# A change to a kernel

A Trainium2 kernel in raw Bass. Each change is traced through the code before it is run; then its result is given, and at the end why.

## The inputs

From the reference program:

~~~python
kernel_name = 'mk_seq_preln_d1_jaxref_r4_fe9ed5'
_drawn_inputs = setup_inputs
def setup_inputs(seed: int=0):
    np.random.seed(seed)
    _w = jnp.asarray
    def _L0_attn_setup():
        import jax, jax.numpy as jnp
        import numpy as np
        MODEL_DIM = 256
        NUM_HEADS = 16
        HEAD_DIM = MODEL_DIM // NUM_HEADS
        WINDOW_SIZE = 64
        BATCH = 1
        SEQ_LEN = 1024
        def local_causal_bias(seq_len, window_size, dtype):
            i = jnp.arange(seq_len)[:, None]
            j = jnp.arange(seq_len)[None, :]
            allowed = (j <= i) & (j > i - window_size)
            neg_inf = jnp.array(-jnp.inf, dtype=dtype)
            return jnp.where(allowed, jnp.array(0.0, dtype=dtype), neg_inf)
        key = jax.random.key(seed)
        k_h, k_q, k_k, k_v, k_o = jax.random.split(key, 5)
        s = 1.0 / np.sqrt(MODEL_DIM)
        hidden = jax.random.normal(k_h, (BATCH, SEQ_LEN, MODEL_DIM), dtype=jnp.float32)
        Wq = jax.random.normal(k_q, (MODEL_DIM, MODEL_DIM), dtype=jnp.float32) * s
        Wk = jax.random.normal(k_k, (MODEL_DIM, MODEL_DIM), dtype=jnp.float32) * s
        Wv = jax.random.normal(k_v, (MODEL_DIM, MODEL_DIM), dtype=jnp.float32) * s
        Wo = jax.random.normal(k_o, (MODEL_DIM, MODEL_DIM), dtype=jnp.float32) * s
        return {'hidden': hidden, 'Wq': Wq, 'Wk': Wk, 'Wv': Wv, 'Wo': Wo}
    _L0_attn_in = _L0_attn_setup()
    def _L0_ffn_setup():
        import jax, jax.numpy as jnp
        import numpy as np
        EPS = 1e-05
        def _quantize(W):
            gamma = jnp.mean(jnp.abs(W))
            return jnp.clip(jnp.round(W / (gamma + EPS)), -1.0, 1.0)
        key = jax.random.key(seed)
        k_x, k_w1, k_b1, k_w2, k_b2 = jax.random.split(key, 5)
        n_embd = 256
        d_ff = 4 * n_embd
        B, S = (4, 1024)
        bound1 = 1.0 / np.sqrt(n_embd)
        bound2 = 1.0 / np.sqrt(d_ff)
        x = jax.random.normal(k_x, (B, S, n_embd), dtype=jnp.float32)
        W1 = jax.random.uniform(k_w1, (d_ff, n_embd), jnp.float32, -bound1, bound1)
        b1 = jax.random.uniform(k_b1, (d_ff,), jnp.float32, -bound1, bound1)
        W2 = jax.random.uniform(k_w2, (n_embd, d_ff), jnp.float32, -bound2, bound2)
        b2 = jax.random.uniform(k_b2, (n_embd,), jnp.float32, -bound2, bound2)
        return {'x': x, 'W1': W1, 'b1': b1, 'W2': W2, 'b2': b2}
    _L0_ffn_in = _L0_ffn_setup()
    _d = {'L0_attn_hidden': _L0_attn_in['hidden'], 'L0_attn_Wq': _L0_attn_in['Wq'], 'L0_attn_Wk': _L0_attn_in['Wk'], 'L0_attn_Wv': _L0_attn_in['Wv'], 'L0_attn_Wo': _L0_attn_in['Wo'], 'L0_ffn_W1': _L0_ffn_in['W1'], 'L0_ffn_b1': _L0_ffn_in['b1'], 'L0_ffn_W2': _L0_ffn_in['W2'], 'L0_ffn_b2': _L0_ffn_in['b2']}
    _x0 = _d['L0_attn_hidden']
    _d['L0_attn_hidden'] = jax.random.normal(jax.random.fold_in(jax.random.key(seed), 1), (4, 2048, 256), dtype=_x0.dtype)
    del _x0
    return _d
def setup_inputs(seed=0):
    import zlib
    import numpy as np
    out = dict(_drawn_inputs(seed))
    spreads = {}
    factors = {'L0_ffn_b1': 22.137, 'L0_ffn_b2': 64.0}
    for name, (base, spread) in spreads.items():
        noise = np.random.default_rng([zlib.crc32(name.encode()), seed]).standard_normal(out[name].shape)
        drawn = base * np.exp(spread * noise) if base else spread * noise
        out[name] = jnp.asarray(drawn.astype(out[name].dtype))
    for name, factor in factors.items():
        out[name] = (out[name] * factor).astype(out[name].dtype)
    return out
~~~

## The kernel

This version passes the check below. Parts that the changes do not touch are left out, as marked.

~~~python
import concourse.bass as bass
from concourse import mybir
from contextlib import ExitStack
TOK, D, F = 8192, 256, 1024
CH = 512
NCH = TOK // CH
PER_BATCH = 2048 // CH
NQ = NCH * 16
NEG = -1e30
BIG = 61440.0
NX = 6
PARTS = ((0, 0), (1, 0), (0, 1))
WS = 256.0
V_LATE = 10
A_T, A_Q, A_K, A_V = (1, 2), (5, 14), (6, 15), (10, 13)
A_STATS, A_RSTD, A_NORM = (-24, -14), -12, (-7, -6)
N_STATS, N_RSTD, N_NORM = ((-20, 1, 11), (-11, 2, 17)), (-11, 3, 21), ((-11, 7, 23), (-11, 9, 22))
Q_DMA, K_DMA, V_DMA, A_CARRY = (7, 20), (15, 22), 17, 1
C_WO, C_STATS, C_RSTD = (8, 11), (10, 14), (12, 16)
C_T, C_F, C_Y = (12, 17), (14, 20), (18, 25)
OUT_DMA, X_DMA = (23, 29), 36
X_LATE = (2, 8, 17, 25)
PV_LAG, O_ADD, O_SPLIT = 8, 9, 15
R_INV, R_PARK, R_WIDEN, R_MUL = 9, 10, 11, 13
L_MAX, L_EXP, L_TURN, L_PART = 0, 1, 2, 3
NP = 3
W_WO, K_MASK = (-9, -4), (7, 11)
V_CLEAR = (5, 7, 9, 11, 15, 18, 22, 26)
W_ABS, W_TERNARY, W_FOLD = (-8, -8, 1, 3), (6, 8, 10, 12, 14, 16, 18, 20), (15, 16, 17, 18, 19, 20)
SLOTS = range(-44, NQ + 48)
def chunk_at(n, pos, first):
    c, r = divmod(n - pos, 16)
    c += first
    return c if r == 0 and 0 <= c < NCH else None
def stage_a(n, pos):
    return chunk_at(n, pos, 1)
def norm_at(n, pos, front):
    c = stage_a(n, pos)
    return 1 + front.index(n) if n in front else c if c == 0 or c and c > len(front) else None
def v_at(n, t):
    c = stage_a(n, A_V[t])
    return c if t else 1 if n == V_LATE else None if c == 1 else c
def spread(n, pos, soonest):
    c = stage_a(n, pos)
    return 0 if n == soonest - 16 else c or None
def stage_c(n, pos):
    return chunk_at(n, pos, -1)
def pair_at(n, lag):
    h, r = divmod(n - lag, 8)
    return divmod(h, 2) if r == 0 and 0 <= h < 2 * NCH else None
def group_at(n, lag):
    g, r = divmod(n - lag, 4)
    return g if r == 0 and 0 <= g < 4 * NCH else None
def values_at(n, lag):
    return 0 if n == lag + 2 else group_at(n, lag) or None
def _turns():
    pos = {("C", "wo0"): C_WO[0], ("C", "wo1"): C_WO[1]}
    for h in range(2):
        pos["C", f"t{h}"] = C_T[h]
        pos["C", f"y{h}"] = C_Y[h]
        for f in range(4):
# ... lines 62 to 67 left out
    for slot, _, _, stage, c, name in sorted(order):
        nxt = nxt + 1 if slot >= W_FOLD[5] + 2 else (nxt + 1) % 2
        bank = 4 + nxt % 4
        if stage == "A" and c == 0 and name < 6:
            bank = name - 2 if name >= 2 else name + 2
        turn[stage, c, name] = bank, holder.get(bank)
# ... lines 74 to 77 left out
TURN, USE, SPLIT = _turns()
def build(nc, x_d, wq_d, wk_d, wv_d, wo_d, w1_d, b1_d, w2_d, b2_d, identf_d, maskf_d, smask_d, kmask_d, out_d):
    f32, f16, b16 = mybir.dt.float32, mybir.dt.float16, mybir.dt.bfloat16
    ALU, ACT, AX = mybir.AluOpType, mybir.ActivationFunctionType, mybir.AxisListType
    x_t = x_d.rearrange("b s d -> (b s) d").rearrange("(c t p) d -> c p t d", p=128, t=4)
    out_t = out_d.rearrange("b s d -> (b s) d").rearrange("(c t p) d -> c p t d", p=128, t=4)
    with ExitStack() as ctx:
        def sb(name, shape, dt):
            return ctx.enter_context(nc.sbuf_tensor(name, shape, dt))
        def sem(name):
            return ctx.enter_context(nc.semaphore(name))
# ... lines 89 to 117 left out
        rstdC = [sb(f"rstdC{i}", [128, 2], f32) for i in range(2)]
        qst = [sb(f"qs{t}", [128, 2, CH], f16) for t in range(2)]
        kst = [[sb(f"kst{b}{t}", [128, 2, 64 + CH], f16) for t in range(2)] for b in range(2)]
        qbd = [sb(f"qbd{t}", [128, 2, 4, 128, 4], f16) for t in range(2)]
        qm = sb("qm", [128, 2, 4, 128, 4], f16)
        ks = [sb(f"k{g}", [128, 1 + g // 2, 64 + CH], f16) for g in range(4)]
        kw = [sb(f"kw{g}", [128, 16, 96], f16) for g in range(2)]
        vd = sb("vd", [128, 4, 2, 4, 16, 4], f16)
        vb = [sb(f"vb{i}", [128, 4, 4, 2, 4, 16, 4], f16) for i in range(3)]
# ... lines 127 to 131 left out
        rturn = [sb(f"rturn{t}", [128, 2, 32], f32) for t in range(2)]
        rwide = [sb(f"rwide{t}", [128, CH], f32) for t in range(2)]
        th = [sb(f"th{i}", [128, 1600], f16) for i in range(2)]
        tl = [sb(f"tl{i}", [128, 1600], f16) for i in range(2)]
        osum = sb("osum", [128, 2, CH], f32)
        ohalf = sb("ohalf", [64, CH], f32)
        oT = [sb(f"oT{p}", [128, 2, CH], f16) for p in "hl"]
        hT = [sb(f"hT{p}", [128, 8, CH // 2], f16) for p in "hl"]
        gpart = sb("gpart", [128, 2, 2], f32)
        gsum = sb("gsum", [128, 2], f32)
        thr = sb("thr", [128, 2], f32)
        nthr = sb("nthr", [128, 2], f32)
        parked = [nc.dram_tensor(f"parked{t}", (2, 128, 32), f32, kind="Internal").ap() for t in range(2)]
        banks = [ctx.enter_context(nc.psum_tensor(f"ps{i}", [128, 512], f32)) for i in range(8)]
        sbank, pvbank, cbank = banks[0:3], banks[3], banks[6:8]
        d_x = [sem(f"d_x{i}") for i in range(NX)]
        d_xb, d_id, d_m, d_b = sem("d_xb"), sem("d_id"), sem("d_m"), sem("d_b")
        d_w = {n: sem(f"d_w{n}") for n in "qkvo12"}
        d_q = [sem(f"d_q{t}") for t in range(2)]
        d_k = [sem(f"d_k{g}") for g in range(4)]
        d_v = [sem(f"d_v{b}") for b in range(3)]
        d_out = [sem(f"d_out{i}") for i in range(2)]
        d_p, d_r = ([sem(f"{n}{t}") for t in range(2)] for n in ("d_p", "d_r"))
        s_sc, s_pv, s_a, s_c = sem("s_sc"), sem("s_pv"), sem("s_a"), sem("s_c")
        s_wp, s_tp, s_gt, s_fp = sem("s_wp"), sem("s_tp"), sem("s_gt"), sem("s_fp")
        s_mx, s_rd, s_rt, s_on, s_tr = sem("s_mx"), sem("s_rd"), sem("s_rt"), sem("s_on"), sem("s_tr")
        s_alo, s_cdv, s_osum = sem("s_alo"), sem("s_cdv"), sem("s_osum")
        s_stA, s_agA, s_mvA, s_xnA = sem("s_stA"), sem("s_agA"), sem("s_mvA"), sem("s_xnA")
        s_stC, s_agC, s_mvC, s_xnC = sem("s_stC"), sem("s_agC"), sem("s_mvC"), sem("s_xnC")
        s_const, s_wlo, s_fc = sem("s_const"), sem("s_wlo"), sem("s_fc")
        s_xn0 = sem("s_xn0")
        s_gs, s_thr, s_tb, s_td = sem("s_gs"), sem("s_thr"), sem("s_tb"), sem("s_td")
        s_fe = sem("s_fe")
        s_ex, s_ahi, s_chi = sem("s_ex"), sem("s_ahi"), sem("s_chi")
        s_oc, s_whi, s_abs, s_mask = sem("s_oc"), sem("s_whi"), sem("s_abs"), sem("s_mask")
        s_lo, s_powA, s_rsA, s_powC, s_rsC = (
            sem("s_lo"), sem("s_powA"), sem("s_rsA"), sem("s_powC"), sem("s_rsC"))
        s_car, s_oh, s_ol, s_hp = sem("s_car"), sem("s_oh"), sem("s_ol"), sem("s_hp")
        d_s, d_km, s_zk, s_zm, s_kw = sem("d_s"), sem("d_km"), sem("s_zk"), sem("s_zm"), sem("s_kw")
        s_bz, s_bh, s_bias, s_zq, s_zv = sem("s_bz"), sem("s_bh"), sem("s_bias"), sem("s_zq"), sem("s_zv")
        nat = {n: xs[2 + i // 2][:, 2 * (i % 2):2 * (i % 2) + 2, :] for i, n in enumerate("qkvo")}
        n1, n2 = (vb[2][:, 2 * i:2 * i + 2].rearrange("p m a b c d e -> p (m a b c d e)").bitcast(f32) for i in range(2))
        junk = [osum[:, i, :].bitcast(f16) for i in range(2)]
        n1, n2 = n1.rearrange("p (a b) -> p a b", b=256), n2.rearrange("p (a b) -> p a b", b=1024)
        smask, kmask = pr[0][:, 0:256].bitcast(f16), oT[1][:, 1, 0:96]
        bt = (hT[0][:, :, :].rearrange("p a b -> p (a b)").bitcast(f32), hT[1][:, 0:2, :].rearrange("p a b -> p (a b)").bitcast(f32))
        below = hT[1][:, 4:8, :].rearrange("p a b -> p (a b)").bitcast(f32)
        def by_four(bank):
            return bank[:, :].rearrange("p (b q) -> p q b", b=4)
        def a_bank(c, w):
            return banks[TURN["A", c, w - 8 * c][0]]
        def c_bank(c, name):
            return banks[TURN["C", c, name][0]]
        def place_k(e, c, t):
            e.wait_ge(s_alo, 8 * c + 4 + 4 * t)
            if c >= 1:
                e.wait_ge(s_car, 2 * (c - 1) + t + 1)
            else:
                e.wait_ge(s_zk, 2)
            for g in (2 * t, 2 * t + 1):
                if c >= 1:
                    e.wait_ge(s_sc, 16 * (c - 1) + 4 * g + 4)
                if c == 1 and t == 0:
                    e.wait_ge(s_kw, g + 1)
                w, src = 64 + CH, kst[c % 2][t][:, :, :].tensor
                row = 64 * (g % 2) * 2 * w
                if t:
                    e.dma_start(ks[g][:, :, :].rearrange("p m n -> p (m n)"),
                                bass.AP(tensor=src, offset=row, ap=[[2 * w, 64], [0, 2], [1, 2 * w]])).then_inc(d_k[g], 16)
                else:
                    e.dma_start(ks[g][:, 0, :], bass.AP(tensor=src, offset=row, ap=[[2 * w, 64], [0, 2], [1, w]])
                                ).then_inc(d_k[g], 16)
                    e.dma_start(bass.AP(tensor=kw[g][:, :, :].tensor, offset=0, ap=[[2 * 1536, 64], [1, 1536]]),
                                bass.AP(tensor=src, offset=row + w, ap=[[2 * w, 64], [32, 16], [1, 96]])).then_inc(d_k[g], 16)
        def place_q(e, c, t, parts=(0, 1, 2)):
            if c >= 1:
                e.wait_ge(s_sc, 16 * (c - 1) + 8 * t + 8)
            else:
                e.wait_ge(s_zq, 1)
            for i in parts:
                to, v = ((qbd[t], 0), (qm, 0), (qbd[t], 1))[i]
                if to is qm and (t == 1 or c == 0):
                    continue
                if to is qm and c == 1:
                    e.wait_ge(s_zm, 1)
                e.wait_ge((s_ahi, s_alo)[v], 8 * c + 3 + 4 * t)
                for h in range(4):
                    e.dma_start(bass.AP(tensor=to[:, :, :, :, :].tensor, offset=(32 * h + v) * 4096 + 128 * h,
                                        ap=[[2 * 4096, 16], [512, 8], [1, 128]]),
                                qst[t][32 * h:32 * h + 32, v, :]).then_inc(d_q[t], 16)
        def queries_placed(c, t):
            return 16 * (8 * (c + 1) + (0 if t else 4 * c))
        NKD = (2, 1)
        block = ctx.enter_context(nc.Block())
        @block.sync
        def _(e):
            def place_v(c, m):
                b = c % 3
                e.wait_ge(s_alo, 8 * c + 6)
                e.wait_ge(s_zv, min(c, 2) + 1)
                if c >= 3:
                    e.wait_ge(s_pv, 4 * (c - 1))
                for h in range(4):
                    src = vd[32 * m:32 * m + 32, :, :, h].rearrange("p t v d g -> p (t v) (d g)")
                    dst = vb[b][32 * h:32 * h + 32, m, :, :, h].rearrange("p t v d g -> p (t v) (d g)")
                    e.dma_start(dst, src).then_inc(d_v[b], 16)
            e.dma_start(xs[0][:, 0:2, :], x_t[0][:, 0:2, :]).then_inc(d_x[0], 16)
            e.dma_start(identf[:, :], identf_d).then_inc(d_id, 16)
            e.dma_start(kmask, kmask_d).then_inc(d_km, 16)
            e.dma_start(smask, smask_d).then_inc(d_s, 16)
            for t in range(2):
                e.dma_start(nat["q"][:, t, :], wq_d[128 * t:128 * t + 128].rearrange("(g r) d -> r g d", g=2)
                            ).then_inc(d_w["q"], 16)
            for n, d in (("k", wk_d), ("v", wv_d)):
                e.dma_start(nat[n], d.rearrange("(t p) d -> p t d", p=128)).then_inc(d_w[n], 16)
            e.dma_start(pr[1][:, :], maskf_d).then_inc(d_m, 16)
            e.wait_ge(s_bz, 1)
            for r in (0, 32):
                e.dma_start(bt[0][r:r + 1, :], b1_d.rearrange("(a n) -> a n", a=1)).then_inc(d_b, 16)
                e.dma_start(bt[1][r:r + 1, :], b2_d.rearrange("(a n) -> a n", a=1)).then_inc(d_b, 16)
            e.dma_start(n1, w1_d.rearrange("(t p) d -> p t d", p=128)).then_inc(d_w["1"], 16)
            e.dma_start(n2, w2_d.rearrange("(t p) f -> p t f", p=128)).then_inc(d_w["2"], 16)
            for n in SLOTS:
                for t in range(2):
                    c = spread(n, Q_DMA[t], A_Q[t] + 2)
                    if c is not None:
                        place_q(e, c, t, (0, 1, 2) if c or t else (0,))
                    c = spread(n, K_DMA[t], A_K[t] + 2)
                    if c is not None:
                        place_k(e, c, t)
                c = spread(n, V_DMA, 17)
                if c is not None:
                    for m in range(4):
                        place_v(c, m)
        @block.gpsimd
        def _(e):
            def clear_keys_and_queries():
                e.memset(bt[0][:, :], 0.0)
                e.memset(bt[1][:, :], 0.0).then_inc(s_bz, 1)
                for t in range(2):
                    ins = e.memset(kst[0][t][:, :, 0:64], 0.0)
                ins.then_inc(s_zk, 1)
                for t in range(2):
                    ins = e.memset(qbd[t][:, :, :, :, :].rearrange("p g a j b -> p (g a j b)").bitcast(f32), 0.0)
                ins.then_inc(s_zq, 1)
            def mask_queries():
                e.wait_ge(d_s, 16)
                e.tensor_copy(qm[:, :, :, :, :].rearrange("p g a j b -> p (g a) (j b)").bitcast(f32),
                              pr[0][:, 0:256].unsqueeze(1).to_broadcast([128, 8, 256])).then_inc(s_zm, 1)
            def clear_keys():
                for g in range(2):
                    ins = e.memset(kw[g][:, :, :].rearrange("p a b -> p (a b)").bitcast(f32), 0.0)
                ins.then_inc(s_zk, 1)
            def mask_keys(g):
                e.wait_ge(d_km, 16)
                e.wait_ge(s_sc, 4 * g + 4)
                e.tensor_copy(kw[g][:, :, :], kmask.unsqueeze(1).to_broadcast([128, 16, 96])).then_inc(s_kw, 1)
            def carry(c):
                for t in range(2):
                    e.wait_ge(s_alo, 8 * (c - 1) + 4 + 4 * t)
                    if c >= 2:
                        for g in (2 * t, 2 * t + 1):
                            e.wait_ge(d_k[g], 16 * NKD[g // 2] * (c - 1))
                    e.tensor_copy(kst[c % 2][t][:, :, 0:64], kst[1 - c % 2][t][:, :, CH:]).then_inc(s_car, 1)
            def clear_values(b, m):
                ins = e.memset(vb[b][:, m].rearrange("p a b c d e -> p (a b c d e)").bitcast(f32), 0.0)
                if m == 3:
                    ins.then_inc(s_zv, 1)
            def biases():
                e.wait_ge(d_b, 64)
                e.tensor_copy(bp[:, 0:F], bt[0][:, :])
                e.tensor_copy(bp[:, F:], bt[1][:, :]).then_inc(s_bh, 1)
            def fold_consts():
                e.wait_ge(d_id, 16)
                last = identf[:, 127:128].to_broadcast([128, 128])
                e.tensor_scalar(fold[0][:, :], last, -1.0, None, ALU.mult)
                e.tensor_tensor(fold[1][:, :], identf[:, :], last, ALU.subtract)
                e.tensor_copy(identh[:, :], identf[:, :])
                e.memset(fold[2][:, :], 0.0)
                e.memset(fold[3][:, :], 0.0)
                e.memset(xnC[:, :, D - 1:D], 1.0 + 2.0 ** -12).then_inc(s_fc, 1)
                e.wait_ge(s_fc, 1)
                e.memset(fold[2][0:1, 127:128], 1.0)
                e.memset(fold[3][32:33, 127:128], 4096.0).then_inc(s_fc, 1)
            def bias_low():
                e.wait_ge(s_bh, 1)
                e.tensor_tensor(bp[32:64, 0:F], bt[0][32:64, :], bp[32:64, 0:F], ALU.subtract)
                e.tensor_tensor(bp[32:64, F:], bt[1][32:64, :], bp[32:64, F:], ALU.subtract).then_inc(s_bias, 1)
            def rstd_a(c):
                m = c % 2
                e.wait_ge(s_mvA, c + 1)
                if c >= 2:
                    e.wait_ge(s_xnA, 2 * c - 2)
                e.tensor_tensor(rstdA[m][:, :], veA[:, :], mhalf[:, :], ALU.pow).then_inc(s_powA, 1)
                e.wait_ge(s_powA, c + 1)
                e.tensor_tensor(shiftA[m][:, :], meanA[:, :], rstdA[m][:, :], ALU.mult).then_inc(s_rsA, 1)
            def rstd_c(h):
                m = h % 2
                e.wait_ge(s_mvC, h + 1)
                if h >= 2:
                    e.wait_ge(s_xnC, h - 1)
                e.tensor_tensor(rstdC[m][:, :], veC[:, :], mhalf[:, 0:2], ALU.pow).then_inc(s_powC, 1)
                e.wait_ge(s_powC, h + 1)
                e.tensor_tensor(shiftC[m][:, :], meanC[:, :], rstdC[m][:, :], ALU.mult).then_inc(s_rsC, 1)
            def o_norm(c, t):
                e.wait_ge(d_r[t], 16 * (c + 1))
                e.wait_ge(s_osum, 4 * c + 2 * t + 2)
                e.tensor_tensor(osum[:, t, :], osum[:, t, :], rwide[t][:, :], ALU.mult).then_inc(s_on, 1)
            def o_split(c, t):
                e.wait_ge(s_on, 2 * c + t + 1)
                if c >= 1:
                    e.wait_ge(s_c, USE[c - 1, "wo1"] + 1)
                e.tensor_copy(oT[0][:, t, :], osum[:, t, :]).then_inc(s_oh, 1)
                e.wait_ge(s_oh, 2 * c + t + 1)
                e.tensor_tensor(oT[1][:, t, :], osum[:, t, :], oT[0][:, t, :], ALU.subtract).then_inc(s_ol, 1)
            def second_norm(u):
                for t in (2 * u, 2 * u + 1):
                    ins = e.tensor_scalar(xnA[:, t, :], xs[1][:, t, :], rstdA[1][:, t:t + 1], shiftA[1][:, t:t + 1],
                                          ALU.mult, ALU.add)
                ins.then_inc(s_xnA, 1)
            def c_norm(c, u):
                h = 2 * c + u
                e.wait_ge(s_rsC, h + 1)
                if h >= 1:
                    e.wait_ge(s_c, USE[(h - 1) // 2, f"t{(h - 1) % 2}"] + 1)
                for t in range(2):
                    ins = e.tensor_scalar(xnC[:, t, 0:D - 1], xs[c % NX][:, 2 * u + t, 0:D - 1], rstdC[u][:, t:t + 1],
                                          shiftC[u][:, t:t + 1], ALU.mult, ALU.add)
                ins.then_inc(s_xnC, 1)
            def low(n):
                g = n // 4
                o = slice(384 * (n % 4), 384 * (n % 4) + 384)
                e.wait_ge(s_tr, n + 1)
                if g >= 2:
                    e.wait_ge(s_pv, g - 1)
                e.tensor_copy(th[g % 2][:, o], pt[n % 3][:, :]).then_inc(s_hp, 1)
                e.wait_ge(s_hp, n + 1)
                e.tensor_tensor(tl[g % 2][:, o], pt[n % 3][:, :], th[g % 2][:, o], ALU.subtract).then_inc(s_lo, 1)
            for n in SLOTS:
                if n == SLOTS[0]:
                    clear_keys_and_queries()
                    e.wait_ge(s_const, 1)
                if n == -16:
                    e.wait_ge(s_xnA, 2)
                    e.wait_ge(s_xn0, 1)
                    mask_queries()
                    clear_keys()
                if n == N_RSTD[0] + 1:
                    for m in range(4):
                        clear_values(0, m)
                if n in K_MASK:
                    mask_keys(K_MASK.index(n))
                if n == 0:
                    biases()
                    fold_consts()
                    e.wait_ge(s_fc, 2)
                    bias_low()
                    e.wait_ge(s_bias, 1)
                for h in range(2):
                    c = stage_c(n, C_RSTD[h])
                    if c is not None:
                        rstd_c(2 * c + h)
                        c_norm(c, h)
                c = norm_at(n, A_RSTD, N_RSTD)
                if c is not None:
                    rstd_a(c)
                if c == 1:
                    e.wait_ge(s_rsA, 2)
                    e.wait_ge(s_a, 2)
                    second_norm(0)
                    second_norm(1)
                c = stage_a(n, A_CARRY)
                if c is not None and c >= 1:
                    carry(c)
                if n in V_CLEAR:
                    b, m = divmod(V_CLEAR.index(n) + 4, 4)
                    if b == 2:
                        e.wait_ge(s_td, 4 if m < 2 else 8)
                    clear_values(b, m)
                if 0 <= n - L_PART < NQ:
                    low(n - L_PART)
                ct = pair_at(n, R_MUL)
                if ct is not None:
                    o_norm(*ct)
                ct = pair_at(n, O_SPLIT)
                if ct is not None:
                    o_split(*ct)
        @block.scalar
        def _(e):
            def park_r(c, t):
                e.wait_ge(s_rt, 2 * c + t + 1)
                if c >= 1:
                    e.wait_ge(d_r[t], 16 * c)
                e.dma_start(parked[t].rearrange("g p q -> p g q"), rturn[t][:, :, :]).then_inc(d_p[t], 16)
            def widen_r(c, t):
                e.wait_ge(d_p[t], 16 * (c + 1))
                if c >= 1:
                    e.wait_ge(s_on, 2 * (c - 1) + t + 1)
                e.dma_start(rwide[t][:, :], bass.AP(tensor=parked[t].tensor, offset=0, ap=[[1024, 8], [0, 16], [1, 512]])
                            ).then_inc(d_r[t], 16)
            def store(c, u):
                e.wait_ge(s_cdv, USE[c, f"y{u}"] + 1)
                e.dma_start(out_t[c][:, 2 * u:2 * u + 2, :], xs[c % NX][:, 2 * u:2 * u + 2, :]).then_inc(d_out[c % 2], 16)
            def load_x(c):
                e.dma_start(xs[c % NX][:, :, :], x_t[c]).then_inc(d_x[c % NX], 16)
            def masks():
                e.wait_ge(d_id, 16)
                e.activation(identb[:, :], identf[:, :], ACT.Copy)
                e.wait_ge(d_m, 16)
                e.activation(maskf[:, :], pr[1][:, :], ACT.Copy).then_inc(s_mask, 1)
            def weights(ws):
                for w in ws:
                    n, t = "qkvo"[w // 2], w % 2
                    e.wait_ge(s_wp, w + 1)
                    hi, src = wT[n][0][:, t, :], banks[4 + w % 4][:, 0:256]
                    if n == "v":
                        hi, src = hi.rearrange("p (a g) -> p g a", g=4), src.rearrange("p (g a) -> p g a", g=4)
                    e.activation(hi, src, ACT.Copy,
                                 scale=WS * (0.25 if n == "q" else 1.0)).then_inc(s_whi, 1)
            def magnitudes(j):
                e.wait_ge(d_w["2"], 16)
                w = n2.rearrange("p a b -> p (a b)")[:, 1024 * (j % 2):1024 * (j % 2) + 1024]
                e.activation(junk[j % 2], w, ACT.Abs, accum_out=gpart[:, 1, j % 2:j % 2 + 1]).then_inc(s_abs, 1)
            def fold_w1(j):
                cols = slice(512 * (j % 2), 512 * (j % 2) + 512)
                dst = (w1T[:, 0, cols], w1L[:, cols], w1T[:, 1, cols])[j // 2]
                e.wait_ge(s_fp, j + 1)
                e.activation(dst, cbank[0][:, :], ACT.Copy).then_inc(s_fe, 1)
            def exps(n):
                p, m, bank = pr[n % NP], negm[n % 4], sbank[n % 3]
                r = rsum[n // 8 % 2][:, n // 4 % 2, n % 4, :]
                e.wait_ge(s_mx, n + 1)
                if n >= NP:
                    e.wait_ge(s_tr, n - NP + 1)
                if n >= 16:
                    e.wait_ge(s_rd, n // 8 - 1)
                for u in range(4):
                    ins = e.activation(p[:, 96 * u:96 * u + 96], bank[:, 96 * u:96 * u + 96], ACT.Exp,
                                       bias=m[:, u:u + 1], accum_out=r[:, u:u + 1])
                ins.then_inc(s_ex, 1)
            def a_norm(c, u):
                e.wait_ge(s_rsA, c + 1)
                if c >= 1:
                    e.wait_ge(s_a, 8 * (c - 1) + 2)
                for t in (2 * u, 2 * u + 1) if c else (0,):
                    ins = e.activation(xnA[:, t, :], xs[c % NX][:, t, :], ACT.Identity,
                                       bias=shiftA[c % 2][:, t:t + 1], scale=rstdA[c % 2][:, t:t + 1])
                ins.then_inc(s_xnA, 1 if c else 2)
            def a_t(c, k):
                w = 8 * c + k
                e.wait_ge(s_a, w + 1)
                e.activation(xTA[0][:, k, :], a_bank(c, w)[:, :], ACT.Copy).then_inc(s_ahi, 1)
            def a_q(c, t):
                w = 8 * c + 2 + 4 * t
                e.wait_ge(s_a, w + 1)
                if c >= 1:
                    e.wait_ge(d_q[t], queries_placed(c - 1, t))
                e.activation(qst[t][:, 0, :].rearrange("p (q b) -> p q b", b=4), by_four(a_bank(c, w)), ACT.Copy, scale=1 / WS).then_inc(s_ahi, 1)
            def a_k(c, t):
                w = 8 * c + 3 + 4 * t
                e.wait_ge(s_a, w + 1)
                if c >= 2:
                    e.wait_ge(s_car, 2 * (c - 2) + t + 1)
                    for g in (2 * t, 2 * t + 1):
                        e.wait_ge(d_k[g], 16 * NKD[g // 2] * (c - 1))
                e.activation(kst[c % 2][t][:, 0, 64:], a_bank(c, w)[:, :], ACT.Copy, scale=1 / WS).then_inc(s_ahi, 1)
            def a_v(c, u):
                w = 8 * c + 4 + u
                e.wait_ge(s_a, w + 1)
                if c >= 1:
                    e.wait_ge(d_v[(c - 1) % 3], 256 * ((c - 1) // 3 + 1))
                e.activation(vd[:, 2 * u:2 * u + 2, 0].rearrange("p t h d g -> p t (h d g)"),
                             a_bank(c, w)[:, :].rearrange("p (a b) -> p a b", b=256), ACT.Copy, scale=1 / WS).then_inc(s_ahi, 1)
            def o_copy(gg):
                e.wait_ge(s_pv, gg + 1)
                e.activation(ohalf[:, :], pvbank[0:64, :], ACT.Copy).then_inc(s_oc, 1)
            def c_t(c, h):
                e.wait_ge(s_c, USE[c, f"t{h}"] + 1)
                e.activation(xTC[0][:, :, :].rearrange("p a b -> p (a b)"), c_bank(c, f"t{h}")[:, :],
                             ACT.Copy).then_inc(s_chi, 1)
            def c_f(c, h, f):
                e.wait_ge(s_c, USE[c, f"f{h}{f}"] + 1)
                e.activation(hT[0][:, 2 * f:2 * f + 2, :].rearrange("p a b -> p (a b)"), c_bank(c, f"f{h}{f}")[:, :],
                             ACT.Relu).then_inc(s_chi, 1)
            for n in SLOTS:
# ... lines 517 to 527 left out
                if n == A_K[0] + 2 - 16:
                    place_q(e, 0, 0, (2,))
                if n in X_LATE:
                    j = X_LATE.index(n)
                    e.wait_ge(s_wlo, 8 if j else 4)
                    load_x(2 + j)
# ... lines 534 to 538 left out
                c = stage_c(n, X_DMA)
                if c is not None and c + NX < NCH:
                    e.wait_ge(d_out[c % 2], 32 * (c // 2 + 1))
                    load_x(c + NX)
# ... lines 543 to 578 left out
                for u in range(2):
                    c = norm_at(n, A_NORM[u], N_NORM[u])
                    if c is not None and (c, u) != (0, 1) and c != 1:
                        a_norm(c, u)
            e.wait_ge(d_out[0], 32 * NCH // 2)
            e.wait_ge(d_out[1], 32 * NCH // 2)
        @block.vector
        def _(e):
            def consts():
                e.memset(mhalf[:, :], -0.5).then_inc(s_const, 1)
                e.memset(mvA[:, :, 2:3], 1e-5)
                e.memset(onesf[:, :], 1.0)
                e.memset(ones[:, :], 1.0).then_inc(s_const, 1)
                e.memset(mvC[:, :, 2:3], 1e-5)
                for t in range(2):
                    e.memset(rden[t][:, :, 16:32], 0.0)
            def weights(ws):
                for w in ws:
                    n, t, bank = "qkvo"[w // 2], w % 2, banks[4 + w % 4]
                    hi, lo, src = wT[n][0][:, t, :], wT[n][1][:, t, :], bank[:, 0:256]
                    if n == "v":
                        hi, lo = (z.rearrange("p (a g) -> p g a", g=4) for z in (hi, lo))
                        src = src.rearrange("p (g a) -> p g a", g=4)
                    e.wait_ge(s_whi, w + 1)
                    e.scalar_tensor_tensor(out=lo, in0=src, scalar=WS * (0.25 if n == "q" else 1.0), in1=hi,
                                           op0=ALU.mult, op1=ALU.subtract).then_inc(s_wlo, 1)
            def magnitudes():
                e.wait_ge(d_w["1"], 16)
                e.tensor_reduce(gpart[:, 0, :], n1.rearrange("p (k a) b -> p k (a b)", k=2), AX.X, ALU.add,
                                apply_absolute_value=True)
            def sums():
                e.wait_ge(s_abs, 2)
                e.tensor_reduce(gsum[:, :], gpart[:, :, :], AX.X, ALU.add).then_inc(s_gs, 1)
            def thresholds():
                e.wait_ge(s_gt, 1)
                e.tensor_scalar(thr[:, :], cbank[0][:, 0:2], 1.0 / (D * F), 1e-5, ALU.mult, ALU.add).then_inc(s_thr, 1)
                e.wait_ge(s_thr, 1)
                e.tensor_scalar(nthr[:, :], thr[:, :], -0.5, None, ALU.mult).then_inc(s_thr, 1)
                e.wait_ge(s_thr, 2)
                e.tensor_scalar(thr[:, :], thr[:, :], 0.5, None, ALU.mult).then_inc(s_thr, 1)
                e.wait_ge(s_thr, 3)
# ... lines 620 to 632 left out
            def biggest(n):
                e.wait_ge(s_sc, n + 1)
                if n >= 4:
                    e.wait_ge(s_ex, n - 3)
                e.tensor_reduce(negm[n % 4][:, :], sbank[n % 3][:, 0:384].rearrange("p (a b) -> p a b", b=96),
                                AX.X, ALU.max, negate=True).then_inc(s_mx, 1)
            def inverse(c, t):
                e.wait_ge(s_ex, 16 * c + 8 * t + 8)
                e.reciprocal(rden[t][:, :, 0:16], rsum[t][:, :, :, :].rearrange("p g i u -> p g (i u)")).then_inc(s_rd, 1)
            def turn_inverse(c, t):
                e.wait_ge(s_rd, 2 * c + t + 1)
                if c >= 1:
                    e.wait_ge(d_p[t], 16 * c)
                e.transpose(rturn[t][:, :, :].rearrange("p g q -> p (g q)"), rden[t][:, :, :].rearrange("p g q -> p (g q)")).then_inc(s_rt, 1)
            def turn(n):
                e.wait_ge(s_ex, n + 1)
                if n >= 3:
                    e.wait_ge(s_lo, n - 2)
                e.transpose(pt[n % 3][:, :], pr[n % NP][:, :]).then_inc(s_tr, 1)
            def first_norm():
                e.wait_ge(s_powA, 1)
                for t in range(1, 4):
                    ins = e.tensor_scalar(xnA[:, t, :], xs[0][:, t, :], meanA[:, t:t + 1], rstdA[0][:, t:t + 1],
                                          ALU.add, ALU.mult)
                ins.then_inc(s_xn0, 1)
            def a_stats(c, u):
                e.wait_ge(d_x[c % NX], 16 * (c // NX + 1))
                if c == 0 and u:
                    e.wait_ge(d_xb, 16)
                for t in (2 * u, 2 * u + 1):
                    e.bn_stats(stA[:, t, :], xs[c % NX][:, t, :]).then_inc(s_stA, 1)
            def a_aggr(c):
                e.wait_ge(s_stA, 4 * c + 4)
                if c >= 1:
                    e.wait_ge(s_rsA, c)
                for t in range(4):
                    ins = e.bn_aggr(mvA[:, t, 0:2], stA[:, t, :])
                ins.then_inc(s_agA, 1)
                e.wait_ge(s_agA, c + 1)
                e.tensor_reduce(meanA[:, :], mvA[:, :, 0:1], AX.X, ALU.max, negate=True)
                e.tensor_reduce(veA[:, :], mvA[:, :, 1:3], AX.X, ALU.add).then_inc(s_mvA, 1)
            def a_t(c, k):
                w = 8 * c + k
                e.wait_ge(s_ahi, w + 1)
                e.tensor_tensor(xTA[1][:, k, :], a_bank(c, w)[:, :], xTA[0][:, k, :],
                                ALU.subtract).then_inc(s_alo, 1)
            def a_q(c, t):
                w = 8 * c + 2 + 4 * t
                e.wait_ge(s_ahi, w + 1)
                hi, lo = (qst[t][:, v, :].rearrange("p (q b) -> p q b", b=4) for v in range(2))
                e.scalar_tensor_tensor(out=lo, in0=by_four(a_bank(c, w)), scalar=1 / WS, in1=hi,
                                       op0=ALU.mult, op1=ALU.subtract).then_inc(s_alo, 1)
            def a_k(c, t):
                w = 8 * c + 3 + 4 * t
                hi, lo = (kst[c % 2][t][:, v, 64:] for v in range(2))
                e.wait_ge(s_ahi, w + 1)
                e.scalar_tensor_tensor(out=lo, in0=a_bank(c, w)[:, :], scalar=1 / WS, in1=hi,
                                       op0=ALU.mult, op1=ALU.subtract).then_inc(s_alo, 1)
            def a_v(c, u):
                w = 8 * c + 4 + u
                hi, lo = (vd[:, 2 * u:2 * u + 2, v].rearrange("p t h d g -> p t (h d g)") for v in range(2))
                e.wait_ge(s_ahi, w + 1)
                e.scalar_tensor_tensor(out=lo, in0=a_bank(c, w)[:, :].rearrange("p (a b) -> p a b", b=256),
                                       scalar=1 / WS, in1=hi, op0=ALU.mult, op1=ALU.subtract).then_inc(s_alo, 1)
            def o_add(gg):
                c, g = gg // 4, gg % 4
                e.wait_ge(s_oc, gg + 1)
                if c >= 1:
                    e.wait_ge(s_ol, 2 * (c - 1) + g // 2 + 1)
                e.tensor_tensor(osum[64 * (g % 2):64 * (g % 2) + 64, g // 2, :], pvbank[64:128, :], ohalf[:, :],
                                ALU.add).then_inc(s_osum, 1)
            def residual(c, u, name):
                x2 = xs[c % NX][:, 2 * u:2 * u + 2, :].rearrange("p a b -> p (a b)")
                e.wait_ge(s_c, USE[c, name] + 1)
                e.scalar_tensor_tensor(out=x2, in0=c_bank(c, name)[:, :], scalar=1 / WS if name[0] == "w" else 1.0,
                                       in1=x2, op0=ALU.mult, op1=ALU.add).then_inc(s_cdv, 1)
# ... lines 709 to 722 left out
            def c_t(c, h):
                e.wait_ge(s_chi, SPLIT[c, f"t{h}"] + 1)
                e.tensor_tensor(xTC[1][:, :, :].rearrange("p a b -> p (a b)"), c_bank(c, f"t{h}")[:, :],
                                xTC[0][:, :, :].rearrange("p a b -> p (a b)"),
                                ALU.subtract).then_inc(s_cdv, 1)
            def c_f(c, h, f):
                hi, lo = (hT[p][:, 2 * f:2 * f + 2, :].rearrange("p a b -> p (a b)") for p in range(2))
                e.wait_ge(s_chi, SPLIT[c, f"f{h}{f}"] + 1)
                e.scalar_tensor_tensor(out=lo, in0=c_bank(c, f"f{h}{f}")[:, :], scalar=0.0, in1=hi,
                                       op0=ALU.max, op1=ALU.subtract).then_inc(s_cdv, 1)
            for n in SLOTS:
# ... lines 734 to 790 left out
                for u in range(2):
                    c = norm_at(n, A_STATS[u], N_STATS[u])
                    if c is not None:
                        a_stats(c, u)
# ... lines 795 to 797 left out
                    if c is not None:
                        c_stats(c, u)
        @block.tensor
        def _(e):
            def weights(ws):
                for w in ws:
                    n, t, bank = "qkvo"[w // 2], w % 2, banks[4 + w % 4]
                    e.wait_ge(d_w[n], 32 if n == "q" else 16)
                    if w >= 4:
                        e.wait_ge(s_wlo, w - 3)
                    for c in range(2):
                        ins = e.transpose(bank[:, c * 128:(c + 1) * 128], nat[n][:, c, t * 128:(t + 1) * 128],
                                          identf[:, :])
                    ins.then_inc(s_wp, 1)
            def mean():
                e.wait_ge(s_gs, 1)
                e.matmul(cbank[0][:, 0:2], onesf[:, 0:128], gsum[:, :], start=True, stop=True).then_inc(s_gt, 1)
            def ternary(j):
# ... lines 816 to 823 left out
                for k in range(4):
                    if j < 4:
                        src = n1[:, 4 * (j % 2) + k, (j // 2) * 128:(j // 2) * 128 + 128]
                    else:
                        f = 2 * (j - 4) + k // 2
                        src = n2[:, k % 2, f * 128:f * 128 + 128]
                    ins = e.transpose(bank[:, k * 128:(k + 1) * 128], src, identf[:, :])
                ins.then_inc(s_tp, 1)
            def fold_w1(j):
                bank, cols = cbank[0], slice(512 * (j % 2), 512 * (j % 2) + 512)
                if j == 0:
                    e.wait_ge(s_fc, 2)
                    e.wait_ge(s_bias, 1)
                if j == 0:
                    e.wait_ge(s_td, 4)
                else:
                    e.wait_ge(s_fe, j)
                if j < 2:
                    e.matmul(bank[:, :], identh[:, :], w1T[:, 0, cols], start=True, stop=False)
                    ins = e.matmul(bank[:, :], fold[0][:, :], w1T[:, 1, cols], start=False, stop=True)
                else:
                    e.matmul(bank[:, :], fold[1][:, :], w1T[:, 1, cols], start=True, stop=False)
                    ins = e.matmul(bank[:, :], fold[2 if j >= 4 else 3][:, :], bp[:, cols], start=False, stop=True)
                ins.then_inc(s_fp, 1)
            def scores(n):
                c, g, iq = n // 16, n // 4 % 4, n % 4
                bank = sbank[n % 3]
                first = c % PER_BATCH == 0 and iq == 0
                if n >= 3:
                    e.wait_ge(s_ex, n - 2)
                else:
                    e.wait_ge(s_mask, 1)
                    e.wait_ge(s_alo, n + 3)
                e.wait_ge(d_q[g // 2], queries_placed(c, g // 2))
                e.wait_ge(d_k[g], 16 * NKD[g // 2] * (c + 1))
                if first:
                    e.matmul(bank[:, 0:384], identb[:, :], maskf[:, :], start=True, stop=False, skip_group_check=True)
                elif g >= 2 or c == 0:
                    ends = bank[:, 0:384].rearrange("p (u j k) -> p u j k", j=3, k=32)[:, :, 0:3:2, :]
                    seen = maskf[:, 288:384].rearrange("p (j k) -> p j k", k=32)[:, 0:3:2, :]
                    e.matmul(ends, identb[:, :], seen.unsqueeze(1).to_broadcast([128, 4, 2, 32]), start=True, stop=False,
                             skip_group_check=True)
                for u in range(4):
                    blk = 4 * iq + u
                    for m in range(2):
                        to = qm if g < 2 and m and c else qbd[g // 2]
                        keys = kw[g][:, blk, :] if g < 2 and m else ks[g][:, m, 32 * blk:32 * blk + 96]
                        ins = e.matmul(bank[:, 96 * u:96 * u + 96], to[:, g % 2, blk % 4, :, blk // 4], keys,
                                       start=(g < 2 and c > 0 and not first and m == 0 and u == 0),
                                       stop=(m == 1 and u == 3), skip_group_check=True)
                ins.then_inc(s_sc, 1)
            def values(gg):
                c, g = gg // 4, gg % 4
                e.wait_ge(s_lo, 4 * gg + 4)
                e.wait_ge(d_v[c % 3], 256 * (c // 3 + 1))
                if gg >= 1:
                    e.wait_ge(s_osum, gg)
                else:
                    e.wait_ge(s_alo, 6)
                k0 = 0 if c % PER_BATCH == 0 else -2
                for k in range(k0, 16):
                    i0, i1 = max(k, 0), min(k + 3, 16)
                    off, num = 64 * i0 + 32 * k + 64, i1 - i0
                    lhs = vb[(c if k >= 0 else c - 1) % 3][:, k % 4, k % 16 // 4, :, :, :, g].rearrange("p v h d -> p (v h d)")
                    for tt in (th, tl):
                        rhs = tt[gg % 2][:, off:off + 64 * num].rearrange("p (a b) -> p a b", b=64)[:, :, 0:32]
                        ins = e.matmul(pvbank[:, 32 * i0:32 * i1], lhs, rhs, start=(k == k0 and tt is th),
                                       stop=(k == 15), skip_group_check=True)
                ins.then_inc(s_pv, 1)
            def free(stage, c, name):
                bank, held = TURN[stage, c, name]
                if held is None and bank < 4:
                    return banks[bank]
                if held is None and bank < 6:
                    e.wait_ge(s_wlo, 6)
                elif held is None:
                    e.wait_ge(s_fe, 6)
                    e.wait_ge(s_td, 8)
                elif held[0] == "A":
                    e.wait_ge(s_alo, 8 * held[1] + held[2] + 1)
                else:
                    e.wait_ge(s_cdv, USE[held[1:]] + 1)
                return banks[bank]
            def a_t(c, k):
                bank = free("A", c, k)
                for t in range(4):
                    if t % 2 == 0:
                        e.wait_ge(s_xnA, 2 * c + 1 + t // 2)
                    if c == 0 and t == 1:
                        e.wait_ge(s_xn0, 1)
                    ins = e.transpose(bank[:, 128 * t:128 * t + 128], xnA[:, t, k * 128:(k + 1) * 128], identf[:, :])
                ins.then_inc(s_a, 1)
            def a_qk(c, t, n):
# ... lines 917 to 919 left out
                for wp, xp in PARTS:
                    if c == 0 and not xp:
                        e.wait_ge((s_whi, s_wlo)[wp], 2 + 2 * "qk".index(n))
                    if xp:
# ... lines 924 to 955 left out
            def c_t(c, h):
                e.wait_ge(s_xnC, 2 * c + h + 1)
                bank = free("C", c, f"t{h}")
                for k in range(2):
                    for t in range(2):
                        at = (k * 2 + t) * 128
                        ins = e.transpose(bank[:, at:at + 128], xnC[:, t, k * 128:(k + 1) * 128], identf[:, :])
                ins.then_inc(s_c, 1)
            def c_f(c, h, f):
# ... lines 965 to 968 left out
                for j in range(2):
                    ff, o = slice((2 * f + j) * 128, (2 * f + j + 1) * 128), slice(j * 256, j * 256 + 256)
                    for xp in range(2):
                        if xp:
                            e.wait_ge(s_cdv, USE[c, f"t{h}"] + 1)
                        for k in range(2):
                            w = w1L[:, ff] if xp and k else w1T[:, k, ff]
                            ins = e.matmul(bank[:, o], w, xTC[xp][:, k, :], start=(xp + k == 0),
                                           stop=(xp + k == 2))
                ins.then_inc(s_c, 1)
            def c_y(c, h, t):
                bank = free("C", c, f"y{h}")
                o = slice(t * 256, (t + 1) * 256)
                e.matmul(bank[:, o], ones[:, 0:128], bp[:, F:], start=True, stop=False)
                for hp, done, count in ((0, s_chi, SPLIT), (1, s_cdv, USE)):
                    for f in range(8):
                        if f % 2 == 0:
                            e.wait_ge(done, count[c, f"f{h}{f // 2}"] + 1)
                        ins = e.matmul(bank[:, o], hT[hp][:, f, t * 128:(t + 1) * 128], w2T[:, f, :],
                                       start=False, stop=(f == 7 and hp == 1))
                if t:
                    ins.then_inc(s_c, 1)
            def idle(count):
                for _ in range(count):
                    e.matmul(banks[1][:, 0:256], ones[:, 0:128], ones[:, :], start=True, stop=True)
# ... lines 994 to 1046 left out
_INS = ["L0_attn_hidden", "L0_attn_Wq", "L0_attn_Wk", "L0_attn_Wv", "L0_attn_Wo",
# ... lines 1048 to 1053 left out
    seen = (k <= q + 64) & (k > q) & (u >= 0)
# ... lines 1055 to 1064 left out
def kernel(**inputs):
# ... lines 1066 to 1070 left out
    for name, a in [(n, inputs[n]) for n in _INS] + list(_constants().items()):
        a = np.ascontiguousarray(a)
        arrays[f"in_{name}"] = a
        args.append(nc.dram_tensor(f"in_{name}", a.shape, mybir.dt.from_np(a.dtype), kind="ExternalInput").ap())
    out = nc.dram_tensor("out", (4, 2048, 256), mybir.dt.float32, kind="ExternalOutput").ap()
# ... lines 1076 to 1079 left out
~~~

## The check

Each version is built for the chip and then run in the instruction-level simulator with its race detector on. The run must end, and the outputs must be finite and agree with the reference within bounds. A version can fail by a data race, a semaphore race, a deadlock, NaN or inf, wrong values, a read of memory that it has not written, or a refusal by the build. The simulator fills memory that was never written with NaN and refuses most reads of bytes that still belong to an earlier tile. The race detector takes semaphore waits and drains, with what follows from them, as order. Queue order serves between TensorE's matmuls and transposes, except in the row-tile case below; on another engine it does not order a compute instruction's write after an earlier compute instruction's read, whatever the distance. It also counts as data races, when nothing orders them, two engines on one PSUM bank and 32-partition quadrant, reads included; two matmuls from different row tiles of one tiling mode into one bank and quadrant; and two Pool instructions in which different Q7 cores both read or both write the same 16 partitions, the cores being counted from each operand's start partition. A wait on an engine's compute instruction covers its earlier compute instructions. Most reads of SBUF or PSUM bytes last written under another tensor's name are refused, padding included.

## Change 1, to the kernel above

~~~diff
--- before.py
+++ after.py
@@ -14,12 +14,12 @@
 V_LATE = 10
 A_T, A_Q, A_K, A_V = (1, 2), (5, 14), (6, 15), (10, 13)
 A_STATS, A_RSTD, A_NORM = (-24, -14), -12, (-7, -6)
-N_STATS, N_RSTD, N_NORM = ((-20, 1, 11), (-11, 2, 17)), (-11, 3, 21), ((-11, 7, 23), (-11, 9, 22))
+N_STATS, N_RSTD, N_NORM = ((-20, 3, 11), (-11, 4, 17)), (-11, 5, 21), ((-11, 7, 23), (-11, 9, 22))
 Q_DMA, K_DMA, V_DMA, A_CARRY = (7, 20), (15, 22), 17, 1
 C_WO, C_STATS, C_RSTD = (8, 11), (10, 14), (12, 16)
 C_T, C_F, C_Y = (12, 17), (14, 20), (18, 25)
 OUT_DMA, X_DMA = (23, 29), 36
-X_LATE = (2, 8, 17, 25)
+X_LATE = (0, 8, 17, 25)
 PV_LAG, O_ADD, O_SPLIT = 8, 9, 15
 R_INV, R_PARK, R_WIDEN, R_MUL = 9, 10, 11, 13
 L_MAX, L_EXP, L_TURN, L_PART = 0, 1, 2, 3
@@ -176,6 +176,7 @@
         smask, kmask = pr[0][:, 0:256].bitcast(f16), oT[1][:, 1, 0:96]
         bt = (hT[0][:, :, :].rearrange("p a b -> p (a b)").bitcast(f32), hT[1][:, 0:2, :].rearrange("p a b -> p (a b)").bitcast(f32))
         below = hT[1][:, 4:8, :].rearrange("p a b -> p (a b)").bitcast(f32)
+        first_kl = [kw[g][:, :, :].rearrange("p a b -> p (a b)")[:, 0:64 + CH] for g in range(2)]
         def by_four(bank):
             return bank[:, :].rearrange("p (b q) -> p q b", b=4)
         def a_bank(c, w):
@@ -187,7 +188,7 @@
             if c >= 1:
                 e.wait_ge(s_car, 2 * (c - 1) + t + 1)
             else:
-                e.wait_ge(s_zk, 2)
+                e.wait_ge(s_zk, 1)
             for g in (2 * t, 2 * t + 1):
                 if c >= 1:
                     e.wait_ge(s_sc, 16 * (c - 1) + 4 * g + 4)
@@ -201,8 +202,12 @@
                 else:
                     e.dma_start(ks[g][:, 0, :], bass.AP(tensor=src, offset=row, ap=[[2 * w, 64], [0, 2], [1, w]])
                                 ).then_inc(d_k[g], 16)
-                    e.dma_start(bass.AP(tensor=kw[g][:, :, :].tensor, offset=0, ap=[[2 * 1536, 64], [1, 1536]]),
-                                bass.AP(tensor=src, offset=row + w, ap=[[2 * w, 64], [32, 16], [1, 96]])).then_inc(d_k[g], 16)
+                    if c:
+                        e.dma_start(bass.AP(tensor=kw[g][:, :, :].tensor, offset=0, ap=[[2 * 1536, 64], [1, 1536]]),
+                                    bass.AP(tensor=src, offset=row + w, ap=[[2 * w, 64], [32, 16], [1, 96]])).then_inc(d_k[g], 16)
+                    else:
+                        e.dma_start(first_kl[g], bass.AP(tensor=src, offset=row + w, ap=[[2 * w, 64], [0, 2], [1, w]])
+                                    ).then_inc(d_k[g], 16)
         def place_q(e, c, t, parts=(0, 1, 2)):
             if c >= 1:
                 e.wait_ge(s_sc, 16 * (c - 1) + 8 * t + 8)
@@ -278,10 +283,6 @@
                 e.wait_ge(d_s, 16)
                 e.tensor_copy(qm[:, :, :, :, :].rearrange("p g a j b -> p (g a) (j b)").bitcast(f32),
                               pr[0][:, 0:256].unsqueeze(1).to_broadcast([128, 8, 256])).then_inc(s_zm, 1)
-            def clear_keys():
-                for g in range(2):
-                    ins = e.memset(kw[g][:, :, :].rearrange("p a b -> p (a b)").bitcast(f32), 0.0)
-                ins.then_inc(s_zk, 1)
             def mask_keys(g):
                 e.wait_ge(d_km, 16)
                 e.wait_ge(s_sc, 4 * g + 4)
@@ -375,18 +376,18 @@
                     e.wait_ge(s_xnA, 2)
                     e.wait_ge(s_xn0, 1)
                     mask_queries()
-                    clear_keys()
+                    biases()
+                    fold_consts()
+                    e.wait_ge(s_fc, 2)
                 if n == N_RSTD[0] + 1:
                     for m in range(4):
                         clear_values(0, m)
+                    e.wait_ge(s_xnA, 4)
+                    e.wait_ge(s_zv, 1)
+                    bias_low()
+                    e.wait_ge(s_bias, 1)
                 if n in K_MASK:
                     mask_keys(K_MASK.index(n))
-                if n == 0:
-                    biases()
-                    fold_consts()
-                    e.wait_ge(s_fc, 2)
-                    bias_low()
-                    e.wait_ge(s_bias, 1)
                 for h in range(2):
                     c = stage_c(n, C_RSTD[h])
                     if c is not None:
@@ -461,6 +462,8 @@
                 p, m, bank = pr[n % NP], negm[n % 4], sbank[n % 3]
                 r = rsum[n // 8 % 2][:, n // 4 % 2, n % 4, :]
                 e.wait_ge(s_mx, n + 1)
+                if n == 0:
+                    e.wait_ge(s_zm, 1)
                 if n >= NP:
                     e.wait_ge(s_tr, n - NP + 1)
                 if n >= 16:
@@ -867,7 +870,8 @@
                     blk = 4 * iq + u
                     for m in range(2):
                         to = qm if g < 2 and m and c else qbd[g // 2]
-                        keys = kw[g][:, blk, :] if g < 2 and m else ks[g][:, m, 32 * blk:32 * blk + 96]
+                        keys = (ks[g][:, m, 32 * blk:32 * blk + 96] if g >= 2 or not m else kw[g][:, blk, :] if c
+                                else first_kl[g][:, 32 * blk:32 * blk + 96])
                         ins = e.matmul(bank[:, 96 * u:96 * u + 96], to[:, g % 2, blk % 4, :, blk // 4], keys,
                                        start=(g < 2 and c > 0 and not first and m == 0 and u == 0),
                                        stop=(m == 1 and u == 3), skip_group_check=True)
~~~

### Trace

1. Hunks in order.
- `N_STATS` and `N_RSTD` move chunk 2's stats to slots 3, 4 and its rstd to 5. `X_LATE` moves `load_x(2)` from slot 2 to 0 (`xs[2]`, `d_x[2]`).
- `first_kl[g]` is a view of `kw[g]`, columns 0 to 575.
- `place_k` for c=0 waits `s_zk` 1 instead of 2, and for t=0 its second DMA goes to `first_kl[g]`.
- `clear_keys` (the zeros of `kw`, second `s_zk` increment) is gone.
- On Pool, `biases` and `fold_consts` move to slot -16, and `bias_low` to slot -10 behind waits on `s_xnA` 4 and `s_zv` 1.
- `exps(0)` waits `s_zm` 1.
- `scores` for c=0, g<2, m=1 reads `first_kl`.

2. Slots of chunk 2. `norm_at` gives c=1+index for a slot in `front`: stats at 3 and 4, rstd at 5, `N_NORM` at 7 and 9. Order remains load 0, stats 3 and 4, rstd 5, norm 7. The line that places `a_aggr` on Vector is left out. `a_aggr(2)` waits `s_stA` 12, so it must follow slot 4's stats; the old pair (2, 3) had the same spacing as (4, 5). Could bn_stats for chunk 2 overwrite `stA` while `bn_aggr(1)` reads it? `a_aggr(1)` itself waits `s_agA` 2 on Vector, after those reads, so the later bn_stats is ordered.

3. Could the later rstd close a cycle? Pool at slot 5 waits `s_mvA` 3 before it issues `low(2)`. Vector at slot 5 runs `turn(3)`, which needs `s_lo` 1, from `low(0)` at Pool slot 3. `turn(5)`, at slot 7, is the first to need `low(2)`. ACT's `a_norm(2, 0)` waits `s_rsA` 3 at slot 7. PE needs chunk 2's `xnA` at slot 17. Nothing that Vector needs by slot 5 lies behind Pool's slot-5 rstd, so the printed lines show no cycle.

4. `load_x(2)` at ACT slot 0. `nat["q"]` and `nat["k"]` occupy `xs[2]`. The load waits `s_wlo` 4, which follows `s_whi` and `s_wp` for all four q and k halves, hence the PE reads and the weight DMAs. Can ACT block there? Chunk 0's q and k projections sit at slots -11, -10, -2 and -1 and wait for those weights (`s_whi`, `s_wlo`), so the count 4 does not depend on ACT passing slot 0. Closed by `e.wait_ge(s_wlo, 8 if j else 4)`.

5. The `first_kl` DMA. w=576, and the destination is [128, 576] with row stride 1536. The source `[[2*w, 64], [0, 2], [1, w]]` is 64×2×576, the shape the neighbouring `ks[g][:, 0, :]` copy takes. Offset `row + w` selects the low half of `kst[0][0]`, starting at partition 64 for g=1. Destination partitions 2d and 2d+1 both get low key row d. Two DMAs each add 16 to `d_k[g]`, so `16 * NKD * (c + 1)` = 32 still means both landed. All partitions of columns 0 to 575 are written under the `kw` name.

6. Does any read pass those columns? blk = 4·iq+u runs 0 to 15. The first slice is 0:96, a middle one (blk 7) 224:320, the last (blk 15) 480:576. Column 575 is the last byte written. Columns 576 to 1535 stay unwritten until `mask_keys(g)`, whose tensor_copy covers [128, 16, 96] entirely. At c≥1 the reader is `kw[g][:, blk, :]`, and the odd partitions hold kmask as before. The printed lines read `kw` nowhere earlier, so dropping the zeros leaves no NaN.

7. Values at c=0. Queries go to partition 32h+v stepping 2: high on even, low on odd partitions. The low part is placed by ACT's `place_q(e, 0, 0, (2,))`. With m=0, `ks` gives qh·kh + ql·kh. With m=1 the old odd zeros dropped ql·kl; now that tiny term is added, just as g≥2 does. The mask for c=0 comes from `maskf` through the `first` or `elif` matmul, so kmask is not needed. Arithmetic holds.

8. Is `mask_keys` ordered after the PE reads? It waits `s_sc` 4g+4: 4 for g=0 (scores 0–3) and 8 for g=1 (scores 4–7), exactly the chunk-0 scores of that g. Those scores waited `d_k`, so the DMA write is ordered too. `place_k(1, 0)` waits `s_kw` g+1 before its even-partition write. Closed.

9. What travelled with `s_zk` 2? It came after `mask_queries` on Pool, thereby ordering the read of `pr[0]` before `exps(0)` through keys and scores. The new `e.wait_ge(s_zm, 1)` restores it directly. The zeros of `kst[0]` are under the first `s_zk` increment, now the only one, so `wait 1` is exact. `qm` at c=1 waits `s_zm` itself. `kmask` has its own `d_km` wait.

10. Pool at slot -16. `biases` waits `d_b` 64: four DMAs issued by SP after `s_bz`, which Pool raises in slot -44; SP has no other wait in front. `fold_consts` waits `d_id`, whose DMA comes early. Neither depends on Pool passing -16. The two partial memsets start at partitions 0 and 32, so Q7 core 0 serves partition 32, which core 2 served in the full memset. `wait s_fc 1` stands before them, and `wait s_fc 2` after. The Trainium skill's GPSIMD page says that program order does not hold the cores together; these waits do.

11. Pool at slot -10. `bias_low` works on 32:64, again with shifted cores. Before it come `second_norm` and four memsets of `vb[0]`. `s_xnA` reaches 4 by `a_norm(0)` adding 2 and `second_norm` adding 1 twice. Could another increment meet that wait? `a_norm(2, ...)` needs `s_rsA` 3, which Pool makes only at slot 5, so no. `second_norm` is issued at slot -11, ahead of the wait. `s_zv` 1 comes from the m=3 memset of b=0 just issued, and covers Pool's earlier work. After it, `wait s_bias 1` fences the following instructions. The in-place read of `bp` is behind `s_bh` 1.

12. Do moved writes clash? `bt` lies in `hT[0]` and `hT[1][:, 0:2]`; `below` uses `hT[1][:, 4:8]`, disjoint. PE's `fold_w1(0)` still waits `s_fc` 2 and `s_bias` 1, reached earlier. `xnC`'s last column is memset earlier, while `c_norm` writes 0:D-1 only. The declarations of `fold`, `identh` and `bp` are left out; the printed lines alias none of them.

13. Was the old slot-0 fence needed for later Pool work? `carry(1)`, `rstd_a(2)` and `low` start at partition 0 on all cores. `rstd_a(2)` overwrites `rstdA[0]`: ACT's read is under `s_xnA` 2, Vector's `first_norm` read under Pool's slot -16 wait on `s_xn0`. Both stay.

14. Weighing: no printed line yields a failure. The riskiest new access is `exps(0)` overwriting `pr[0]` after `mask_queries`, closed by `e.wait_ge(s_zm, 1)`; next is the partly written `kw`, closed by 32·15+96=576. What remains is the unseen Vector placement of `a_aggr`. The forecast is a pass.

Verdict before the run: it passes the check (chance of passing: 87 in 100).

### Result

The version passed the check.

## Why change 1 passed

A near version failed with a data race:

~~~text
RaceCondition: Serialization hazard (Pool instruction with Q7 core 2 reading SBUF partitions 32-47 then Pool instruction with Q7 core 0 reading SBUF partitions 32-47): the earlier instruction is Pool instruction #30 and engine Pool is only synchronized with Pool instructions through #26 when the current instruction issues; two Q7 cores both reading, or both writing, the same 16 SBUF partitions at the same time can corrupt data and hang the Pool engine (seen on trn2 hardware). Make the Pool engine wait for the earlier instruction's completion before it issues the current one.
Earlier instruction:
[cut]
~~~

From that version to this one:

~~~diff
--- before.py
+++ after.py
@@ -15,10 +15,10 @@
 A_T, A_Q, A_K, A_V = (1, 2), (5, 14), (6, 15), (10, 13)
 A_STATS, A_RSTD, A_NORM = (-24, -14), -12, (-7, -6)
-N_STATS, N_RSTD, N_NORM = ((-20, 1, 11), (-11, 2, 17)), (-11, 3, 21), ((-11, 7, 23), (-11, 9, 22))
+N_STATS, N_RSTD, N_NORM = ((-20, 3, 11), (-11, 4, 17)), (-11, 5, 21), ((-11, 7, 23), (-11, 9, 22))
 Q_DMA, K_DMA, V_DMA, A_CARRY = (7, 20), (15, 22), 17, 1
 C_WO, C_STATS, C_RSTD = (8, 11), (10, 14), (12, 16)
 C_T, C_F, C_Y = (12, 17), (14, 20), (18, 25)
 OUT_DMA, X_DMA = (23, 29), 36
-X_LATE = (2, 8, 17, 25)
+X_LATE = (0, 8, 17, 25)
 PV_LAG, O_ADD, O_SPLIT = 8, 9, 15
 R_INV, R_PARK, R_WIDEN, R_MUL = 9, 10, 11, 13
@@ -383,4 +383,6 @@
                     for m in range(4):
                         clear_values(0, m)
+                    e.wait_ge(s_xnA, 4)
+                    e.wait_ge(s_zv, 1)
                     bias_low()
                     e.wait_ge(s_bias, 1)
~~~

The place where this could most easily have broken is the early `bias_low()`. Its operands start at partition 32, so Q7 core 0 reads 32-47, which core 2 serves in every instruction that starts at partition 0 and covers them.

Before it on Pool come the four `tensor_scalar` instructions of `second_norm` at slot -11 and four `clear_values` memsets at slot -10. The near version issued it straight after them. Its message names core 2 reading 32-47, then core 0, with #30 unordered and Pool synchronised through #26. The pair is not printed, but the gap of four fits `second_norm`: #30 is likely its last `tensor_scalar`, and the later instruction `bias_low`'s first `tensor_tensor`. The memsets' writes against `bias_low`'s write to `bp[32:64]` are a second such pair (not run separately).

This version adds `e.wait_ge(s_xnA, 4)` and `e.wait_ge(s_zv, 1)`. The second follows the m=3 memset and, by the check's rule that a wait on an engine's compute instruction covers its earlier compute instructions, covers all eight. `e.wait_ge(s_bias, 1)` fences what follows. The original kernel was protected because `e.wait_ge(s_fc, 2)` stood directly before `bias_low()`. The rule comes from the message and the check; the Trainium skill's GPSIMD page says that consecutive Pool instructions are no barrier between cores.

On a chip. No chip run of this version is shown, and a pass in the simulator leaves that open.

The trace in hindsight. The forecast was right. Step 11 decided it: it noted "again with shifted cores", listed `second_norm` and the four memsets in front, and closed them with `s_zv` 1. The near version's message confirms that hazard. Recounted: `s_xnA` reaches 2+1+1=4; `low(2)` stands at Pool slot 5 and `turn(5)` at 7; the last key slice is 480:576. Step 14 ranked `pr[0]` and `kw` as riskiest, while the near run broke at `bias_low`. Steps 2, 4 and 12 rested partly on left-out lines: the placement of `a_aggr`, the slots of `weights`, and the declarations of `fold`, `identh` and `bp`. The pass settles those doubts for the simulator only.

To carry over. When a Pool instruction on operands starting at partition 32 is moved, list the Pool instructions now issued before it that start at partition 0, and find a completion wait covering all of them; the fence at the old place does not travel with it.
